# A change to a kernel

A Trainium2 kernel in raw Bass. Each change is traced through the code before it is run; then its result is given, and at the end why.

## The inputs

The reference program's inputs, by name, type and shape:

~~~text
x: float32 [1250, 512]
src: int32 [20000]
dst: int32 [20000]
edge_attr_512: float32 [20000, 512]
L0_gnn_Wq: float32 [512, 512]
L0_gnn_bq: float32 [512]
L0_gnn_Wr: float32 [512, 1536]
L0_gnn_br: float32 [512]
L0_gnn_Wk: float32 [512, 512]
L0_gnn_bk: float32 [512]
L0_gnn_Wv: float32 [512, 512]
L0_gnn_bv: float32 [512]
L0_gnn_Wo: float32 [512, 512]
L0_gnn_bo: float32 [512]
L0_gnn_gamma: float32 [512]
L0_gnn_beta: float32 [512]
L0_mix_w_qkv: float32 [512, 1536]
L0_mix_w_proj: float32 [512, 512]
L0_mix_b_proj: float32 [512]
L0_ffn_w_up: float32 [256, 512]
L0_ffn_w_down: float32 [512, 256]
~~~

## The kernel

This version passes the check below. Parts that the changes do not touch are left out, as marked.

~~~python
import numpy as np
import concourse.bass as bass
# ... lines 3 to 8 stand in the diff
ACT = mybir.ActivationFunctionType
AX = mybir.AxisListType
P = 128
N, D, E, H = 1250, 512, 20000, 8
DH = D // H
C = D // P
NT = -(-N // P)
NP = NT * P
NLAST = N - (NT - 1) * P
ET = -(-E // P)
ELAST = E - (ET - 1) * P
HW = DH + 1
ROW = H * HW
TROW = ROW + H
QROW = D + H
# ... lines 24 to 33 left out
def bc(ap, n):
    return ap.unsqueeze(len(ap.shape)).to_broadcast(list(ap.shape) + [n])
def layer(nc, x, src, dst, ef, Wq, bq, Wr, br, Wk, bk, Wv, bv, Wo, bo, gamma, beta,
          w_qkv, w_proj, b_proj, w_up, w_down, out):
    q_table = nc.dram_tensor("q_table", [NP, QROW], F32, kind="Internal").ap()
    kv_table = nc.dram_tensor("kv_table", [NP, 2 * D], F32, kind="Internal").ap()
    merge = [nc.dram_tensor(f"merge{i}", [NP, TROW], F32, kind="Internal").ap() for i in range(2)]
    top = ExitStack()
    with top:
        def keep(name, shape, dt=F32):
            return top.enter_context(nc.sbuf_tensor(name, shape, dt))
        ident = keep("ident", [P, P])
        xnT = keep("xnT", [P, C, NP])
# ... lines 47 to 53 stand in the diff
                return mid.enter_context(nc.sbuf_tensor(name, shape, dt))
# ... lines 55 to 67 stand in the diff
        def sem(name):
            return ctx.enter_context(nc.semaphore(name))
        raw = sb("raw", [P, C, D])
        raw2 = sb("raw2", [P, C, D])
        wr = sb("wr", [P, C, 3 * D])
        WkT = sb("WkT", [P, C, D])
        WvT = sb("WvT", [P, C, D])
        br_col = sb("br_col", [P, C])
        bkv = sb("bkv", [1, 2 * D])
        stats = sb("stats", [P, NT, 6])
# ... lines 78 to 84 stand in the diff
        ident_step, ones_set = sem("ident_step"), sem("ones_set")
# ... lines 86 to 92 stand in the diff
        @block.sync
        def _(sp):
            sp.wait_ge(x_clear, 1)
            sp.dma_start(res[:, 0:NT - 1, :], x[0:(NT - 1) * P, :].rearrange("(t p) d -> p t d", p=P)).then_inc(x_in, 16)
            sp.dma_start(res[0:NLAST, NT - 1, :], x[(NT - 1) * P:N, :]).then_inc(x_in, 16)
            for i, (w, _) in enumerate(weights):
# ... lines 99 to 102 left out
        def _(pool):
            pool.memset(ident[:, :], 0.0).then_inc(ident_step, 1)
            pool.memset(ones[:, :], 1.0).then_inc(ones_set, 1)
            pool.wait_ge(ident_step, 1)
            pool.affine_select(out=ident[:, :], in_=ident[:, :], compare_op=ALU.not_equal, fill=1.0, base=0,
                               pattern=[[-1, P]], channel_multiplier=1).then_inc(ident_step, 1)
        @block.vector
        def _(dve):
            dve.memset(res[:, NT - 1, :], 0.0).then_inc(x_clear, 1)
            dve.wait_ge(x_in, 32)
            for t in range(NT):
                dve.bn_stats(stats[:, t, :], res[:, t, :]).then_inc(stats_done, 1)
# ... lines 115 to 118 left out
            dve.tensor_scalar(std[:, :], mv[:, :, 1], LN_EPS, None, ALU.add).then_inc(var_eps, 1)
            dve.wait_ge(std_done, 1)
            dve.reciprocal(rstd[:, :], std[:, :]).then_inc(rstd_done, 1)
            dve.wait_ge(rstd_done, 1)
            for t in range(NT):
                if t >= 2:
# ... lines 125 to 130 stand in the diff
                dve.tensor_tensor(kv_bias[0:1, half * D:(half + 1) * D], banks[half][0:1, :],
                                  bkv[0:1, half * D:(half + 1) * D], ALU.add).then_inc(fold_copied, 1)
        @block.scalar
        def _(act):
            act.dma_start(wr[:, :, :], Wr.rearrange("(c p) i -> p c i", p=P)).then_inc(wr_in, 16)
            act.dma_start(br_col[:, :], br.rearrange("(c p) -> p c", p=P),
                              allow_slow_non_contiguous=True).then_inc(small_in, 16)
            act.dma_start(bkv[:, 0:D], bk.unsqueeze(0)).then_inc(small_in, 16)
            act.dma_start(bkv[:, D:2 * D], bv.unsqueeze(0)).then_inc(small_in, 16)
            act.wait_ge(var_eps, 1)
            act.activation(std[:, :], std[:, :], ACT.Sqrt).then_inc(std_done, 1)
            for k in range(4 * C + NT):
                act.wait_ge(turned, k + 1)
                bank = banks[k % 8][:, :].rearrange("p (c o) -> p c o", c=C)
                if k < 4 * C:
                    to = weights[k // C][1][:, :, (k % C) * P:(k % C + 1) * P]
                else:
                    to = xnT[:, :, (k - 4 * C) * P:(k - 4 * C + 1) * P]
                act.activation(to, bank, ACT.Copy).then_inc(copied, 1)
# ... lines 150 to 158 stand in the diff
            for k in range(4 * C + NT):
                if k >= 8:
                    pe.wait_ge(copied, k - 7)
                if k < 4 * C:
                    pe.wait_ge(w_in[k // C], 16)
                    source = raws[(k // C) % 2][:, k % C, :]
                else:
                    pe.wait_ge(xn_done, k - 4 * C + 1)
                    source = xn[:, (k - 4 * C) % 2, :]
                for c in range(C):
                    last = pe.transpose(banks[k % 8][:, c * P:(c + 1) * P], source[:, c * P:(c + 1) * P], ident[:, :])
# ... lines 170 to 172 left out
            for k in range(24):
                part, ic, half = k // 8, k // 2 % C, k % 2
                if k >= 8:
                    pe.wait_ge(fold_copied, k - 7)
                for rc in range(C):
                    last = pe.matmul(banks[k % 8][:, :], wr[:, rc, part * D + ic * P:part * D + (ic + 1) * P],
                                     (WkT, WvT)[half][:, rc, :], start=rc == 0, stop=rc == C - 1)
                last.then_inc(folded, 1)
            pe.wait_ge(small_in, 48)
            pe.wait_ge(fold_copied, 24)
            for half in range(2):
                for rc in range(C):
                    last = pe.matmul(banks[half][0:1, :], br_col[:, rc:rc + 1], (WkT, WvT)[half][:, rc, :],
                                     start=rc == 0, stop=rc == C - 1)
                last.then_inc(folded, 1)
def node_tables(nc, bq, q_table, kv_table, merge, xnT, ones, WqT, Mn, kv_bias, v2):
    with ExitStack() as ctx:
        def sb(name, shape, dt=F32):
            return ctx.enter_context(nc.sbuf_tensor(name, shape, dt))
        def sem(name):
            return ctx.enter_context(nc.semaphore(name))
# ... lines 194 to 197 left out
        empty = sb("empty", [P, TROW])
        banks = [ctx.enter_context(nc.psum_tensor(f"nbank{i}", [P, D], F32)) for i in range(5)]
        bq_in, done, empty_set, tables_out = sem("bq_in"), sem("done"), sem("empty_set"), sem("tables_out")
        q_copied, kv_copied, own_mul, own_sum, v2_copied = (
            sem("q_copied"), sem("kv_copied"), sem("own_mul"), sem("own_sum"), sem("v2_copied"))
        q_stored = [sem(f"q_stored{i}") for i in range(2)]
        kv_stored = [sem(f"kv_stored{i}") for i in range(2)]
        block = ctx.enter_context(nc.Block())
        @block.sync
        def _(sp):
            sp.dma_start(bq_row[:, :], bq.unsqueeze(0)).then_inc(bq_in, 16)
            for t in range(NT):
                sp.wait_ge(kv_copied, 2 * (t + 1))
                sp.dma_start(kv_table[t * P:(t + 1) * P, :], kv_out[:, t % 2, :]).then_inc(kv_stored[t % 2], 16)
                sp.wait_ge(own_sum, t + 1)
                sp.dma_start(q_table[t * P:(t + 1) * P, :], q_out[:, t % 2, :]).then_inc(q_stored[t % 2], 16)
# ... lines 214 to 217 left out
        def _(pool):
            pool.memset(empty[:, 0:ROW], 0.0).then_inc(empty_set, 1)
            pool.memset(empty[:, ROW:TROW], NEG).then_inc(empty_set, 1)
            pool.wait_ge(empty_set, 2)
            for i in range(2):
                for t in range(NT):
                    pool.dma_start(merge[i][t * P:(t + 1) * P, :], empty[:, :]).then_inc(tables_out, 16)
            pool.wait_ge(tables_out, 16 * 2 * NT)
        @block.tensor
        def _(pe):
            pe.wait_ge(bq_in, 16)
            for t in range(NT):
                for b in range(5):
# ... lines 231 to 239 left out
                    for c in range(C):
                        rhs = WqT[:, c, :] if b == 0 else Mn[:, (b - 1) // 2, c, ((b - 1) % 2) * D:((b - 1) % 2 + 1) * D]
# ... lines 242 to 248 left out
                    last.then_inc(done, 1)
        @block.scalar
        def _(act):
            for t in range(NT):
                act.wait_ge(done, 5 * t + 1)
                if t >= 2:
                    act.wait_ge(q_stored[t % 2], 16 * (t // 2))
                act.activation(q_out[:, t % 2, 0:D], banks[0][:, :], ACT.Copy).then_inc(q_copied, 1)
                if t >= 2:
                    act.wait_ge(kv_stored[t % 2], 16 * (t // 2))
                for half in range(2):
                    act.wait_ge(done, 5 * t + 2 + half)
                    act.activation(kv_out[:, t % 2, half * D:(half + 1) * D], banks[1 + half][:, :],
                                   ACT.Copy).then_inc(kv_copied, 1)
                act.wait_ge(done, 5 * t + 5)
                act.activation(v2[:, t, :], banks[4][:, :], ACT.Copy).then_inc(v2_copied, 1)
        @block.vector
        def _(dve):
            for t in range(NT):
                dve.wait_ge(done, 5 * t + 4)
# ... lines 269 to 271 left out
                dve.tensor_tensor(own[:, :], banks[3][:, :], q_out[:, t % 2, 0:D], ALU.mult).then_inc(own_mul, 1)
                dve.wait_ge(own_mul, t + 1)
                dve.tensor_reduce(q_out[:, t % 2, D:QROW], own[:, :].rearrange("p (h d) -> p h d", h=H),
                                  AX.X, ALU.add).then_inc(own_sum, 1)
def mix_branch(nc, w_qkv, w_proj, b_proj, xnT, ident, ones, res):
    with ExitStack() as ctx:
        def sb(name, shape, dt=F32):
            return ctx.enter_context(nc.sbuf_tensor(name, shape, dt))
        def sem(name):
            return ctx.enter_context(nc.semaphore(name))
# ... lines 282 to 297 left out
        w_in, wp_in = sem("w_in"), sem("wp_in")
        k_done, v_done, q_done = sem("k_done"), sem("v_done"), sem("q_done")
        low, exped, high = sem("low"), sem("exped"), sem("high")
        v_copied, v_ones, kv_added, kvd_zero, kvd_done = (
            sem("v_copied"), sem("v_ones"), sem("kv_added"), sem("kvd_zero"), sem("kvd_done"))
        y_done, z_eps, z_inv, y_scaled, y_turned, yT_copied, p_done, res_done = (
            sem("y_done"), sem("z_eps"), sem("z_inv"), sem("y_scaled"), sem("y_turned"), sem("yT_copied"),
            sem("p_done"), sem("res_done"))
# ... lines 306 to 308 left out
        def _(sp):
            sp.dma_start(w[:, :, :], w_qkv.rearrange("(c p) o -> p c o", p=P)).then_inc(w_in, 16)
            sp.dma_start(wp[:, :, :], w_proj.rearrange("(c p) o -> p c o", p=P)).then_inc(wp_in, 16)
            sp.dma_start(bp[:, :], b_proj.unsqueeze(0)).then_inc(wp_in, 16)
        @block.gpsimd
        def _(pool):
            pool.memset(v1[:, :, :, DH:HW], 1.0).then_inc(v_ones, 1)
            pool.memset(kvd[:, :, :], 0.0).then_inc(kvd_zero, 1)
        @block.vector
        def _(dve):
            for t in range(NT):
                dve.wait_ge(k_done, t + 1)
# ... lines 321 to 326 left out
                dve.scalar_tensor_tensor(kf[:, t % 2, :], kb[t % 2][:, :], 0.0, big[:, t % 2, :],
                                         ALU.max, ALU.add).then_inc(high, 1)
            for j, (c, n0, nn) in enumerate(QJ):
# ... lines 330 to 334 left out
                dve.scalar_tensor_tensor(qfT[:, c, n0:n0 + nn], kb[t % 2][:, 0:nn], 0.0, big[:, t % 2, 0:nn],
                                         ALU.max, ALU.add).then_inc(high, 1)
            dve.wait_ge(kv_added, NT)
            dve.wait_ge(kvd_zero, 1)
            for c in range(C):
                dve.tensor_copy(kvd[0:DH, c, 0:HW], kvb[c][0:DH, 0:HW]).then_inc(kvd_done, 1)
                dve.tensor_copy(kvd[DH:P, c, HW:PAIR], kvb[c][DH:P, HW:PAIR]).then_inc(kvd_done, 1)
            for t in range(NT):
# ... lines 343 to 345 left out
                for b in range(2):
                    heads = kb[b][:, 0:2 * PAIR].rearrange("p (h e) -> p h e", e=HW)
                    dve.tensor_scalar(z[:, 0, 4 * b:4 * b + 4], heads[:, :, DH], MIX_EPS, None,
                                      ALU.add).then_inc(z_eps, 1)
# ... lines 350 to 354 left out
                for b in range(2):
                    heads = kb[b][:, 0:2 * PAIR].rearrange("p (h e) -> p h e", e=HW)
                    dve.tensor_tensor(y[:, t % 2, b * 256:(b + 1) * 256].rearrange("p (h d) -> p h d", d=DH),
                                      heads[:, :, 0:DH], bc(z[:, 1, 4 * b:4 * b + 4], DH), ALU.mult).then_inc(y_scaled, 1)
                dve.wait_ge(p_done, t + 1)
                dve.tensor_tensor(res[:, t, :], vb[1][:, :], res[:, t, :], ALU.add).then_inc(res_done, 1)
        @block.scalar
        def _(act):
            for t in range(NT):
# ... lines 364 to 367 left out
                act.wait_ge(v_done, t + 1)
# ... lines 369 to 371 left out
                act.activation(v1[:, t % 2, :, 0:DH], vb[t % 2][:, :].rearrange("p (h d) -> p h d", h=H),
                               ACT.Copy).then_inc(v_copied, 1)
# ... lines 374 to 378 left out
            for t in range(NT):
# ... lines 380 to 382 left out
                act.activation(yT[:, t % 2, :], vb[0][:, :], ACT.Copy).then_inc(yT_copied, 1)
        @block.tensor
        def _(pe):
# ... lines 386 to 394 left out
            for t in range(NT):
                if t >= 2:
                    pe.wait_ge(high, t - 1)
                for c in range(C):
                    last = pe.matmul(kb[t % 2][:, :], xnT[:, c, t * P:(t + 1) * P], w[:, c, D:2 * D],
                                     start=c == 0, stop=c == C - 1)
                last.then_inc(k_done, 1)
                if t >= 2:
                    pe.wait_ge(v_copied, t - 1)
                for c in range(C):
                    last = pe.matmul(vb[t % 2][:, :], xnT[:, c, t * P:(t + 1) * P], w[:, c, 2 * D:3 * D],
                                     start=c == 0, stop=c == C - 1)
                last.then_inc(v_done, 1)
# ... lines 408 to 410 left out
            for j, (c, n0, nn) in enumerate(QJ):
                pe.wait_ge(high, NT + j - 1)
                for k in range(C):
                    last = pe.matmul(kb[(NT + j) % 2][:, 0:nn], w[:, k, c * P:(c + 1) * P], xnT[:, k, n0:n0 + nn],
# ... lines 415 to 420 left out
            for t in range(NT):
# ... lines 422 to 430 left out
                for c in range(C):
                    last = pe.transpose(vb[0][:, c * P:(c + 1) * P], y[:, t % 2, c * P:(c + 1) * P], ident[:, :])
                last.then_inc(y_turned, 1)
                pe.wait_ge(yT_copied, t + 1)
                if t >= 1:
                    pe.wait_ge(res_done, t)
# ... lines 437 to 443 stand in the diff
        def two(name, shape, dt=F32):
            return [sb(f"{name}{u}", shape, dt) for u in range(2)]
        def sem(name):
            return ctx.enter_context(nc.semaphore(name))
        ident16 = sb("ident16", [P, 4, P], BF16)
        pick = sb("pick", [3 * H, H, P], BF16)
# ... lines 450 to 459 stand in the diff
        count = sb("count", [P, 1])
        put_id = two("put_id", [P, 1], I32)
        kv = two("kv", [P, 2 * D])
        qc = two("qc", [P, QROW])
        old = two("old", [P, TROW])
        new = two("new", [P, TROW])
        score0 = sb("score_sum", [P, H])
        score = two("score", [P, H])
        rest = sb("rest", [P, 2, H])
# ... lines 469 to 476 stand in the diff
        psV = ctx.enter_context(nc.psum_tensor("psV", [P, D], F32))
        psB = ctx.enter_context(nc.psum_tensor("psB", [P, 2, D], F32))
        psS = ctx.enter_context(nc.psum_tensor("psS", [P, 2, D], F32))
        psA = ctx.enter_context(nc.psum_tensor("psA", [P, 2 * D], BF16))
        consts = sem("consts")
# ... lines 482 to 497 stand in the diff
        def over_tiles(eng, engine, body):
            body(0, 0, P)
            body(0, 1, P)
            with nc.Fori(1, J, engines=[engine]) as i:
                j = eng.snap(i)
                body(j, 0, P)
                body(j, 1, P)
            body(J, 0, ELAST)
        def later(j):
            return not (isinstance(j, int) and j == 0)
        def fixed(eng):
            eng.wait_ge(consts, 8)
        def value(eng, v):
            if not isinstance(v, int):
                v = eng.snap(v)
                eng.compute_val(v)
            return v
        @block.sync
        def _(sp):
            def load(j, u, r):
                t = 2 * j + u
                row, before_last, dmas = value(sp, t * P), value(sp, t - 1), value(sp, 16 * j)
                if later(j):
                    fixed(sp)
                    sp.wait_ge(putid_ready, before_last)
                    sp.wait_ge(kv_in[u], dmas)
                    sp.wait_ge(q_in[u], dmas)
                    sp.wait_ge(old_in[u], dmas)
                    sp.wait_ge(turned, before_last)
                sp.dma_start(src_id[u][0:r, :], src[bass.ds(row, r)].unsqueeze(1)).then_inc(ids_in[u], 16)
                sp.dma_start(dst_id[u][0:r, :], dst[bass.ds(row, r)].unsqueeze(1)).then_inc(ids_in[u], 16)
                sp.dma_start(dst_row[u][0:r, 0:r],
                             dst[bass.ds(row, r)].unsqueeze(0).to_broadcast([r, r])).then_inc(ids_in[u], 16)
                sp.dma_start(efs[u][0:r, :], ef[bass.ds(row, r), :]).then_inc(ef_in[u], 16)
            over_tiles(sp, mybir.EngineType.SP, load)
        @block.gpsimd
        def _(pool):
# ... lines 535 to 540 left out
            pool.affine_select(out=before[:, :], in_=before[:, :], compare_op=ALU.is_gt, fill=0.0, base=0,
                               pattern=[[-1, P]], channel_multiplier=1).then_inc(consts, 1)
            for part in range(3):
                pool.wait_ge(consts, 5 + part)
                pool.affine_select(out=pick[:, :, :], in_=pick[:, :, :], compare_op=ALU.not_equal, fill=1.0,
                                   base=-H * part, pattern=[[-1, H], [0, P]], channel_multiplier=1).then_inc(consts, 1)
# ... lines 547 to 567 stand in the diff
                    pool.wait_ge(v_added, before_last)
# ... lines 569 to 583 stand in the diff
        def _(act):
            def turn(j, u, r):
                t = 2 * j + u
# ... lines 587 to 605 stand in the diff
            with nc.Fori(1, J, engines=[mybir.EngineType.Activation]) as i:
                j = act.snap(i)
                turn(j, 0, P)
                rest_of(j - 1, 1, P)
                turn(j, 1, P)
                rest_of(j, 0, P)
            turn(J, 0, ELAST)
            rest_of(J - 1, 1, P)
            rest_of(J, 0, ELAST)
        @block.vector
        def _(dve):
# ... lines 617 to 626 stand in the diff
            def tile(j, u, r):
# ... lines 628 to 638 stand in the diff
                                  ALU.mult).then_inc(apart_ready, 1)
                dve.wait_ge(consts, 5)
                if not first:
                    dve.wait_ge(putid_ready, t)
                dve.tensor_tensor_reduce(out=junk[0:r, 0:r], in0=same[u][0:r, 0:r], in1=before[0:r, 0:r], scale=OOB,
                                         scalar=0.0, op0=ALU.mult, op1=ALU.add,
                                         accum_out=count[0:r, 0:1]).then_inc(counted, 1)
# ... lines 646 to 652 stand in the diff
                dve.wait_ge(k_added, t + 1)
                dve.wait_ge(q_in[u], 16 * (j + 1))
                dve.tensor_tensor(psK[0:r, :], psK[0:r, :], qc[u][0:r, 0:D], ALU.mult).then_inc(k_times_q, 1)
                dve.wait_ge(k_times_q, t + 1)
                dve.tensor_reduce(score0[0:r, :], psK[0:r, :].rearrange("p (h d) -> p h d", h=H), AX.X,
# ... lines 658 to 664 stand in the diff
                    dve.wait_ge(parts_turned, t)
                dve.tensor_copy(parts[0:r, 0:H], score[u][0:r, :]).then_inc(part_step, 1)
                dve.wait_ge(part_step, 4 * t + 1)
                dve.tensor_tensor(rest[0:r, 0, :], score[u][0:r, :], parts[0:r, 0:H], ALU.subtract).then_inc(part_step, 1)
                dve.wait_ge(part_step, 4 * t + 2)
                dve.tensor_copy(parts[0:r, H:2 * H], rest[0:r, 0, :]).then_inc(part_step, 1)
                dve.wait_ge(part_step, 4 * t + 3)
                dve.tensor_tensor(rest[0:r, 1, :], rest[0:r, 0, :], parts[0:r, H:2 * H], ALU.subtract).then_inc(part_step, 1)
                dve.wait_ge(part_step, 4 * t + 4)
                dve.tensor_copy(parts[0:r, 2 * H:3 * H], rest[0:r, 1, :]).then_inc(parts_ready, 1)
                dve.wait_ge(v_done, t + 1)
                dve.tensor_tensor(psV[0:r, :], psV[0:r, :], kv[u][0:r, D:2 * D], ALU.add).then_inc(v_added, 1)
                if not first:
                    merge_step(j if u == 1 else j - 1, 1 - u, P)
                dve.wait_ge(spread, t + 1)
                dve.tensor_reduce(top[u][0:r, :], psB[0:r, :, 0:4 * r].rearrange("p b (h e) -> p b h e", h=4), AX.X,
                                  ALU.max).then_inc(top_ready, 1)
# ... lines 682 to 699 stand in the diff
        def _(pe):
            def turn(j, u, r):
                t = 2 * j + u
                pe.wait_ge(ef_in[u], 16 * (j + 1))
                if not (isinstance(t, int) and t == 0):
                    pe.wait_ge(efT_ready, t)
                for c in range(C):
                    last = pe.transpose(psT[:, c * P:c * P + r], efs[u][0:r, c * P:(c + 1) * P], ident[0:r, 0:r])
# ... lines 708 to 714 stand in the diff
                for b in range(2):
# ... lines 716 to 737 stand in the diff
                pe.transpose(psA[0:3 * H, 0:r], parts[0:r, :], ident16[0:r, 0, 0:r]).then_inc(parts_turned, 1)
                if not first:
                    sum_step(j if u == 1 else j - 1, 1 - u, P)
                pe.wait_ge(partsT_ready, t + 1)
                pe.wait_ge(apart_ready, t + 1)
                if not first:
                    pe.wait_ge(top_ready, t)
# ... lines 745 to 755 left out
            with nc.Fori(1, J - 1, engines=[mybir.EngineType.PE]) as i:
                j = pe.snap(i)
                tile(j, 0, P, (j, 1, P))
                tile(j, 1, P, (j + 1, 0, P))
            tile(J - 1, 0, P, (J - 1, 1, P))
            tile(J - 1, 1, P, (J, 0, ELAST))
            tile(J, 0, ELAST, None)
            sum_step(J, 0, ELAST)
def gnn_end(nc, merge, bo, gamma, beta, ident, xnT, v2, WoT, res):
    with ExitStack() as ctx:
        def sb(name, shape, dt=F32):
            return ctx.enter_context(nc.sbuf_tensor(name, shape, dt))
        def sem(name):
            return ctx.enter_context(nc.semaphore(name))
        rows = sb("rows", [P, 2, 2, TROW])
# ... lines 771 to 773 left out
        part = sb("part", [P, 2, ROW])
        tot = sb("tot", [P, ROW])
# ... lines 776 to 780 left out
        col = sb("col", [P, 3, C])
# ... lines 782 to 784 left out
        banks = [ctx.enter_context(nc.psum_tensor(f"gbank{i}", [P, D], F32)) for i in range(4)]
        rows_in = [sem(f"rows_in{i}") for i in range(2)]
        col_in, step, dif_done, scl_done, g_done, g_turned, gT_done, o_done, oT_done, bn, sd_in, sd_out, norm, back, added = (
            sem(n) for n in ("col_in", "merge_link", "dif_done", "scl_done", "g_done", "g_turned", "gT_done", "o_done",
# ... lines 789 to 791 left out
        REAL = [(0, 512), (512, 512), (1024, N - 1024)]
        @block.sync
        def _(sp):
            for i, v in enumerate((bo, gamma, beta)):
                sp.dma_start(col[:, i, :], v.rearrange("(c p) -> p c", p=P),
                              allow_slow_non_contiguous=True).then_inc(col_in, 16)
            for t in range(NT):
                if t >= 2:
                    sp.wait_ge(g_done, t - 1)
                for i in range(2):
                    sp.dma_start(rows[:, t % 2, i, :], merge[i][t * P:(t + 1) * P, :]).then_inc(rows_in[t % 2], 16)
        @block.vector
        def _(dve):
# ... lines 805 to 809 left out
            for t in range(NT):
                a = rows[:, t % 2, :, :]
                dve.wait_ge(rows_in[t % 2], 32 * (t // 2 + 1))
                link(dve.tensor_tensor(nmax[:, :], a[:, 0, ROW:TROW], a[:, 1, ROW:TROW], ALU.max))
                for i in range(2):
                    last = dve.tensor_tensor(dif[:, i, :], a[:, i, ROW:TROW], nmax[:, :], ALU.subtract)
                    last.then_inc(dif_done, 1)
                dve.wait_ge(scl_done, t + 1)
                for i in range(2):
                    link(dve.tensor_tensor(part[:, i, :].rearrange("p (h e) -> p h e", e=HW),
# ... lines 820 to 833 left out
                dve.tensor_tensor(g[:, t % 2, :], g[:, t % 2, :], own[:, :], ALU.add).then_inc(g_done, 1)
                dve.wait_ge(g_done, t + 1)
            dve.wait_ge(col_in, 48)
            for j, (c, n0, nn) in enumerate(OJ):
                dve.wait_ge(o_done, j + 1)
                dve.scalar_tensor_tensor(oT[:, c, n0:n0 + nn], banks[j % 4][:, 0:nn], col[:, 0, c:c + 1],
                                         xnT[:, c, n0:n0 + nn], ALU.add, ALU.add).then_inc(oT_done, 1)
# ... lines 841 to 845 left out
            dve.tensor_scalar(sd[:, 0, :], mv[:, :, 1], LN_EPS, None, ALU.add).then_inc(sd_in, 1)
# ... lines 847 to 851 left out
            for c in range(C):
                dve.tensor_scalar(oT[:, c, :], oT[:, c, :], sd[:, 3, c:c + 1], sd[:, 2, c:c + 1], ALU.mult,
                                  ALU.add).then_inc(norm, 1)
            for t in range(NT):
                dve.wait_ge(back, t + 1)
                dve.tensor_tensor(res[:, t, :], banks[t % 4][:, :], res[:, t, :], ALU.add).then_inc(added, 1)
        @block.scalar
        def _(act):
            for t in range(NT):
                act.wait_ge(dif_done, 2 * (t + 1))
                act.activation(scl[:, :, :], dif[:, :, :], ACT.Exp, scale=SCALE).then_inc(scl_done, 1)
                act.wait_ge(g_turned, t + 1)
                act.activation(gT[:, :, t * P:(t + 1) * P], banks[t % 4][:, :].rearrange("p (c e) -> p c e", c=C),
                               ACT.Copy).then_inc(gT_done, 1)
# ... lines 866 to 891 left out
def ffn(nc, w_up, w_down, ident, res, out):
    with ExitStack() as ctx:
        def sb(name, shape, dt=F32):
            return ctx.enter_context(nc.sbuf_tensor(name, shape, dt))
        def sem(name):
            return ctx.enter_context(nc.semaphore(name))
# ... lines 898 to 905 left out
        sums = sb("sums", [P, 2])
# ... lines 907 to 911 left out
        xn = sb("fxn", [P, D])
# ... lines 913 to 925 left out
        py = [ctx.enter_context(nc.psum_tensor(f"py{i}", [P, D], F32)) for i in range(2)]
        w_in, cst, idb, step, total, sd_in, sd_out = (sem(n) for n in (
            "fw_in", "fcst", "fidb", "ffn_link", "w_total", "fsd_in", "fsd_out"))
        w_ready, w_turned, w_copied = sem("w_ready"), sem("fw_turned"), sem("fw_copied")
        x_ready, x_turned, xT_ready, h_done, h_ready, h_turned, hT_ready, y_done, y_ready = (sem(n) for n in (
            "fx_ready", "fx_turned", "fxT_ready", "fh_done", "fh_ready", "fh_turned", "fhT_ready", "fy_done", "fy_ready"))
        stored = [sem(f"stored{i}") for i in range(2)]
# ... lines 933 to 947 left out
        def _(dve):
# ... lines 949 to 953 left out
            dve.tensor_copy(ident_b[:, :], ident[:, :]).then_inc(idb, 1)
# ... lines 955 to 968 left out
            dve.tensor_scalar(sd[:, 0, :], mv[:, :, 1], LN_EPS, None, ALU.add).then_inc(sd_in, 1)
# ... lines 970 to 1113 left out
~~~

## The check

Each version is built for the chip and then run in the instruction-level simulator with its race detector on. The run must end, and the outputs must be finite and agree with the reference within bounds. A version can fail by a data race, a semaphore race, a deadlock, NaN or inf, wrong values, a read of memory that it has not written, or a refusal by the build. The simulator fills memory that was never written with NaN and refuses most reads of bytes that still belong to an earlier tile.

## Change 1, to the kernel above

~~~diff
--- before.py
+++ after.py
@@ -3,6 +3,7 @@
 from concourse import mybir
 from contextlib import ExitStack
 F32 = mybir.dt.float32
+F32R = mybir.dt.float32r
 BF16 = mybir.dt.bfloat16
 I32 = mybir.dt.int32
 ALU = mybir.AluOpType
@@ -47,7 +48,8 @@
         res = keep("res", [P, NT, D])
         v2 = keep("v2", [P, NT, D])
         WoT = keep("WoT", [P, C, D])
-        Me = keep("Me", [P, C, 2 * D])
+        Me_hi = keep("Me_hi", [P, C, 2 * D], F32R)
+        Me_lo = keep("Me_lo", [P, C, 2 * D], F32R)
         ones = keep("ones", [1, P])
         with ExitStack() as mid:
             def sb(name, shape, dt=F32):
@@ -55,13 +57,13 @@
             Mn = sb("Mn", [P, 2, C, 2 * D])
             WqT = sb("WqT", [P, C, D])
             kv_bias = sb("kv_bias", [1, 2 * D])
-            prepare(nc, x, Wq, bq, Wr, br, Wk, bk, Wv, bv, Wo, ident, ones, xnT, res, WqT, WoT, Me, Mn, kv_bias)
+            prepare(nc, x, Wq, bq, Wr, br, Wk, bk, Wv, bv, Wo, ident, ones, xnT, res, WqT, WoT, Me_hi, Me_lo, Mn, kv_bias, v2)
             node_tables(nc, bq, q_table, kv_table, merge, xnT, ones, WqT, Mn, kv_bias, v2)
         mix_branch(nc, w_qkv, w_proj, b_proj, xnT, ident, ones, res)
-        edges(nc, src, dst, ef, q_table, kv_table, merge, ident, Me)
+        edges(nc, src, dst, ef, q_table, kv_table, merge, ident, Me_hi, Me_lo)
         gnn_end(nc, merge, bo, gamma, beta, ident, xnT, v2, WoT, res)
         ffn(nc, w_up, w_down, ident, res, out)
-def prepare(nc, x, Wq, bq, Wr, br, Wk, bk, Wv, bv, Wo, ident, ones, xnT, res, WqT, WoT, Me, Mn, kv_bias):
+def prepare(nc, x, Wq, bq, Wr, br, Wk, bk, Wv, bv, Wo, ident, ones, xnT, res, WqT, WoT, Me_hi, Me_lo, Mn, kv_bias, v2):
     with ExitStack() as ctx:
         def sb(name, shape, dt=F32):
             return ctx.enter_context(nc.sbuf_tensor(name, shape, dt))
@@ -78,7 +80,7 @@
         mv = sb("mv", [P, NT, 2])
         std = sb("std", [P, NT])
         rstd = sb("rstd", [P, NT])
-        xn = sb("xn", [P, 2, D])
+        xn = v2[:, 0:2, :]
         banks = [ctx.enter_context(nc.psum_tensor(f"bank{i}", [P, D], F32)) for i in range(8)]
         x_clear, x_in, w_in = sem("x_clear"), sem("x_in"), [sem(f"w_in{i}") for i in range(4)]
         wr_in, small_in = sem("wr_in"), sem("small_in")
@@ -86,7 +88,7 @@
         stats_done, mv_done, var_eps, std_done, rstd_done, xn_done = (
             sem("stats_done"), sem("mv_done"), sem("var_eps"), sem("std_done"), sem("rstd_done"), sem("xn_done"))
         turned, copied = sem("turned"), sem("copied")
-        folded, fold_copied = sem("folded"), sem("fold_copied")
+        folded, fold_copied, hi_ready = sem("folded"), sem("fold_copied"), sem("hi_ready")
         block = ctx.enter_context(nc.Block())
         raws = [raw, raw2]
         weights = [(Wk, WkT), (Wv, WvT), (Wq, WqT), (Wo, WoT)]
@@ -125,6 +127,11 @@
                     dve.wait_ge(turned, 4 * C + t - 1)
                 dve.tensor_scalar(xn[:, t % 2, :], res[:, t, :], mv[:, t, 0:1], rstd[:, t:t + 1],
                                   ALU.subtract, ALU.mult).then_inc(xn_done, 1)
+            for k in range(16, 24):
+                ic, half = k // 2 % C, k % 2
+                dve.wait_ge(hi_ready, k - 15)
+                dve.tensor_tensor(Me_lo[:, ic, half * D:(half + 1) * D], banks[k % 8][:, :],
+                                  Me_hi[:, ic, half * D:(half + 1) * D].bitcast(F32), ALU.subtract).then_inc(fold_copied, 1)
             dve.wait_ge(small_in, 48)
             for half in range(2):
                 dve.wait_ge(folded, 24 + half + 1)
@@ -150,9 +157,11 @@
             for k in range(24):
                 act.wait_ge(folded, k + 1)
                 part, ic, half = k // 8, k // 2 % C, k % 2
-                to = (Me[:, ic, half * D:(half + 1) * D] if part == 2
-                      else Mn[:, part, ic, half * D:(half + 1) * D])
-                act.activation(to, banks[k % 8][:, :], ACT.Copy).then_inc(fold_copied, 1)
+                if part == 2:
+                    act.activation(Me_hi[:, ic, half * D:(half + 1) * D], banks[k % 8][:, :], ACT.Copy).then_inc(hi_ready, 1)
+                else:
+                    act.activation(Mn[:, part, ic, half * D:(half + 1) * D], banks[k % 8][:, :],
+                                   ACT.Copy).then_inc(fold_copied, 1)
         @block.tensor
         def _(pe):
             pe.wait_ge(ident_step, 2)
@@ -437,7 +446,7 @@
                 for c in range(C):
                     pe.matmul(vb[1][:, :], yT[:, t % 2, c * P:(c + 1) * P], wp[:, c, :], start=c == 0, stop=False)
                 pe.matmul(vb[1][:, :], ones[:, :], bp[:, :], start=False, stop=True).then_inc(p_done, 1)
-def edges(nc, src, dst, ef, q_table, kv_table, merge, ident, Me):
+def edges(nc, src, dst, ef, q_table, kv_table, merge, ident, Me_hi, Me_lo):
     with ExitStack() as ctx:
         def sb(name, shape, dt=F32):
             return ctx.enter_context(nc.sbuf_tensor(name, shape, dt))
@@ -450,10 +459,11 @@
         before = sb("before", [P, P])
         efs = two("efs", [P, D])
         efT = two("efT", [P, C, P])
+        efT_hi = two("efT_hi", [P, C, P], F32R)
+        efT_lo = two("efT_lo", [P, C, P], F32R)
         src_id = two("src_id", [P, 1], I32)
         dst_id = two("dst_id", [P, 1], I32)
         dst_row = two("dst_row", [P, P], I32)
-        dst_f = two("dst_f", [P, 1])
         same = two("same", [P, P])
         apart = two("apart", [P, P], BF16)
         junk = sb("junk", [P, P])
@@ -469,8 +479,8 @@
         parts = sb("parts", [P, 3 * H], BF16)
         partsT = sb("partsT", [3 * H, P], BF16)
         top = two("top", [P, H])
-        diff = two("diff", [P, 3 * H])
-        expd = two("expd", [P, 3 * H])
+        diff = two("diff", [P, 2 * H])
+        expd = two("expd", [P, 2 * H])
         wv = two("wv", [P, H, HW])
         psT = ctx.enter_context(nc.psum_tensor("psT", [P, D], F32))
         psK = ctx.enter_context(nc.psum_tensor("psK", [P, D], F32))
@@ -482,16 +492,17 @@
         ids_in, ef_in, kv_in, q_in, old_in, put = ([sem(f"{n}{u}") for u in range(2)] for n in
                                                    ("ids_in", "ef_in", "kv_in", "q_in", "old_in", "put"))
         turned, efT_ready, k_done, v_done = sem("ef_turned"), sem("efT_ready"), sem("k_edges"), sem("v_edges")
-        dstf_ready, same_ready, apart_ready, counted, putid_ready = (
-            sem("dstf_ready"), sem("same_ready"), sem("apart_ready"), sem("counted"), sem("putid_ready"))
+        same_ready, apart_ready, counted, putid_ready = (
+            sem("same_ready"), sem("apart_ready"), sem("counted"), sem("putid_ready"))
         k_added, k_times_q, k_summed, score_ready = (
             sem("k_added"), sem("k_times_q"), sem("k_summed"), sem("score_ready"))
         part_step, parts_ready, parts_turned, partsT_ready, spread = (
             sem("part_step"), sem("parts_ready"), sem("parts_turned"), sem("partsT_ready"), sem("spread"))
-        v_added, top_ready, newmax_ready, diff_step, diff_ready, exp_ready = (
-            sem("v_added"), sem("top_ready"), sem("newmax_ready"), sem("diff_step"), sem("diff_ready"), sem("exp_ready"))
-        wv_ready, summed, sum_scaled, old_scaled, new_ready = (
-            sem("wv_ready"), sem("summed"), sem("sum_scaled"), sem("old_scaled"), sem("new_ready"))
+        v_added, top_ready, newmax_ready, diff_ready, exp_ready = (
+            sem("v_added"), sem("top_ready"), sem("newmax_ready"), sem("diff_ready"), sem("exp_ready"))
+        efT_hi_ready, efT_lo_ready, wv_front, wv_back = (
+            sem("efT_hi_ready"), sem("efT_lo_ready"), sem("wv_front"), sem("wv_back"))
+        summed, old_scaled, new_ready = sem("summed"), sem("old_scaled"), sem("new_ready")
         block = ctx.enter_context(nc.Block())
         J = ET // 2
         assert ET % 2 == 1 and ELAST == 32
@@ -547,21 +558,16 @@
             def fetch(out, table, ids, r, done):
                 pool.indirect_dma_start(out=out[0:r, :], out_offset=None, in_=table[:, :],
                                         in_offset=bass.IndirectOffsetOnAxis(ap=ids[0:r, 0:1], axis=0)).then_inc(done, 16)
-            def store(tp, u, r):
-                pool.wait_ge(exp_ready, tp)
-                pool.tensor_tensor(old[u][0:r, 0:ROW].rearrange("p (h e) -> p h e", e=HW),
-                                   old[u][0:r, 0:ROW].rearrange("p (h e) -> p h e", e=HW),
-                                   bc(expd[u][0:r, H:2 * H], HW), ALU.mult).then_inc(old_scaled, 1)
-                fixed(pool)
-                pool.wait_ge(new_ready, tp)
-                pool.wait_ge(putid_ready, tp)
-                pool.indirect_dma_start(out=merge[u][:, :], out_offset=bass.IndirectOffsetOnAxis(ap=put_id[u][0:r, 0:1], axis=0),
-                                        in_=new[u][0:r, :], in_offset=None, bounds_check=N - 1,
-                                        oob_is_err=False).then_inc(put[u], 16)
-            def move(j, u, r):
-                t = 2 * j + u
-                ids, dmas = value(pool, 48 * (j + 1)), value(pool, 16 * j)
-                now, before_last = value(pool, t), value(pool, t - 1)
+            def low_part(t, j, u, r):
+                pool.wait_ge(efT_ready, value(pool, t + 1))
+                pool.wait_ge(efT_hi_ready, value(pool, t + 1))
+                if later(j):
+                    pool.wait_ge(v_done, value(pool, t - 1))
+                pool.tensor_tensor(efT_lo[u][:, :, 0:r], efT[u][:, :, 0:r], efT_hi[u][:, :, 0:r].bitcast(F32),
+                                   ALU.subtract).then_inc(efT_lo_ready, 1)
+            def fetch_edges(t, j, u, r):
+                ids = value(pool, 48 * (j + 1))
+                before_last = value(pool, t - 1)
                 fixed(pool)
                 pool.wait_ge(ids_in[u], ids)
                 if later(j):
@@ -569,15 +575,49 @@
                     pool.wait_ge(score_ready, before_last)
                 fetch(kv[u], kv_table, src_id[u], r, kv_in[u])
                 fetch(qc[u], q_table, dst_id[u], r, q_in[u])
+            def fetch_old(j, u, r):
                 if later(j):
+                    dmas = value(pool, 16 * j)
                     fixed(pool)
                     pool.wait_ge(put[u], dmas)
                 fetch(old[u], merge[u], dst_id[u], r, old_in[u])
-                if isinstance(t, int) and t == 0:
-                    return
-                store(now, 1 - u, P)
-            over_tiles(pool, mybir.EngineType.Pool, move)
-            store(ET, 0, ELAST)
+            def store(t, u, r):
+                done = value(pool, t + 1)
+                fixed(pool)
+                pool.wait_ge(new_ready, done)
+                pool.wait_ge(putid_ready, done)
+                pool.indirect_dma_start(out=merge[u][:, :], out_offset=bass.IndirectOffsetOnAxis(ap=put_id[u][0:r, 0:1], axis=0),
+                                        in_=new[u][0:r, :], in_offset=None, bounds_check=N - 1,
+                                        oob_is_err=False).then_inc(put[u], 16)
+            def scale_old(t, u, r):
+                pool.wait_ge(exp_ready, value(pool, t + 1))
+                pool.tensor_tensor(old[u][0:r, 0:ROW].rearrange("p (h e) -> p h e", e=HW),
+                                   old[u][0:r, 0:ROW].rearrange("p (h e) -> p h e", e=HW),
+                                   bc(expd[u][0:r, H:2 * H], HW), ALU.mult).then_inc(old_scaled, 1)
+            def move(j, u, r, ahead):
+                t = 2 * j + u
+                if ahead is not None:
+                    ja, ua, ra = ahead
+                    low_part(t + 1, ja, ua, ra)
+                    fetch_edges(t + 1, ja, ua, ra)
+                if not (isinstance(t, int) and t == 0):
+                    store(t - 1, 1 - u, P)
+                scale_old(t, u, r)
+                if ahead is not None:
+                    fetch_old(ja, ua, ra)
+            low_part(0, 0, 0, P)
+            fetch_edges(0, 0, 0, P)
+            fetch_old(0, 0, P)
+            move(0, 0, P, (0, 1, P))
+            move(0, 1, P, (1, 0, P))
+            with nc.Fori(1, J - 1, engines=[mybir.EngineType.Pool]) as i:
+                j = pool.snap(i)
+                move(j, 0, P, (j, 1, P))
+                move(j, 1, P, (j + 1, 0, P))
+            move(J - 1, 0, P, (J - 1, 1, P))
+            move(J - 1, 1, P, (J, 0, ELAST))
+            move(J, 0, ELAST, None)
+            store(2 * J, 0, ELAST)
             pool.wait_ge(put[0], 16 * (J + 1))
             pool.wait_ge(put[1], 16 * J)
         @block.scalar
@@ -587,19 +627,35 @@
                 act.wait_ge(turned, t + 1)
                 if later(j):
                     act.wait_ge(v_done, t - 1)
-                act.activation(efT[u][:, :, 0:r], psT[:, :].rearrange("p (c e) -> p c e", c=C)[:, :, 0:r],
-                               ACT.Copy).then_inc(efT_ready, 1)
-            def rest_of(j, u, r):
+                turned_ef = psT[:, :].rearrange("p (c e) -> p c e", c=C)[:, :, 0:r]
+                act.activation(efT_hi[u][:, :, 0:r], turned_ef, ACT.Copy).then_inc(efT_hi_ready, 1)
+                if later(j):
+                    act.wait_ge(efT_lo_ready, t - 1)
+                act.activation(efT[u][:, :, 0:r], turned_ef, ACT.Copy).then_inc(efT_ready, 1)
+            def spread_parts(j, u, r):
                 t = 2 * j + u
                 act.wait_ge(parts_turned, t + 1)
                 if not (isinstance(t, int) and t == 0):
                     act.wait_ge(spread, t)
                 act.activation(partsT[:, 0:r], psA[0:3 * H, 0:r], ACT.Copy).then_inc(partsT_ready, 1)
-                act.wait_ge(diff_ready, t + 1)
+            def weights(j, u, r):
+                t = 2 * j + u
+                act.wait_ge(diff_ready, 2 * (t + 1))
                 if later(j):
-                    act.wait_ge(new_ready, t - 1)
                     act.wait_ge(old_scaled, t - 1)
+                    act.wait_ge(wv_front, t - 1)
                 act.activation(expd[u][0:r, :], diff[u][0:r, :], ACT.Exp, scale=SCALE).then_inc(exp_ready, 1)
+                act.wait_ge(exp_ready, t + 1)
+                act.wait_ge(v_added, t + 1)
+                if later(j):
+                    act.wait_ge(summed, t - 1)
+                act.activation(wv[u][0:r, :, DH:HW], expd[u][0:r, 0:H].unsqueeze(2), ACT.Copy).then_inc(wv_back, 1)
+                for h in range(4, H):
+                    act.activation(wv[u][0:r, h, 0:DH], psV[0:r, h * DH:(h + 1) * DH], ACT.Copy,
+                                   scale=expd[u][0:r, h:h + 1]).then_inc(wv_back, 1)
+            def rest_of(j, u, r):
+                spread_parts(j, u, r)
+                weights(j, u, r)
             turn(0, 0, P)
             turn(0, 1, P)
             rest_of(0, 0, P)
@@ -617,10 +673,6 @@
             def merge_step(j, u, r):
                 t = 2 * j + u
                 dve.wait_ge(summed, t + 1)
-                sums = psS[0:r, :, 0:4 * HW].rearrange("p b (h e) -> p b h e", e=HW)
-                dve.tensor_tensor(sums, sums, bc(expd[u][0:r, 2 * H:3 * H].rearrange("p (b h) -> p b h", b=2), HW),
-                                  ALU.mult).then_inc(sum_scaled, 1)
-                dve.wait_ge(sum_scaled, t + 1)
                 dve.wait_ge(old_scaled, t + 1)
                 dve.tensor_tensor(new[u][0:r, 0:ROW].rearrange("p (b e) -> p b e", b=2), psS[0:r, :, 0:4 * HW],
                                   old[u][0:r, 0:ROW].rearrange("p (b e) -> p b e", b=2), ALU.add).then_inc(new_ready, 1)
@@ -628,11 +680,9 @@
                 t = 2 * j + u
                 first = isinstance(t, int) and t == 0
                 dve.wait_ge(ids_in[u], 48 * (j + 1))
-                dve.tensor_copy(dst_f[u][0:r, :], dst_id[u][0:r, :]).then_inc(dstf_ready, 1)
-                dve.wait_ge(dstf_ready, t + 1)
                 if later(j):
                     dve.wait_ge(summed, t - 1)
-                dve.tensor_scalar(same[u][0:r, 0:r], dst_row[u][0:r, 0:r], dst_f[u][0:r, 0:1], None,
+                dve.tensor_scalar(same[u][0:r, 0:r], dst_row[u][0:r, 0:r], dst_id[u][0:r, 0:1], None,
                                   ALU.is_equal).then_inc(same_ready, 1)
                 dve.wait_ge(same_ready, t + 1)
                 dve.tensor_scalar(apart[u][0:r, 0:r], same[u][0:r, 0:r], -1.0, -NEG, ALU.add,
@@ -646,7 +696,7 @@
                 dve.wait_ge(counted, t + 1)
                 if later(j):
                     dve.wait_ge(put[u], 16 * j)
-                dve.tensor_tensor(put_id[u][0:r, :], count[0:r, :], dst_f[u][0:r, :], ALU.add).then_inc(putid_ready, 1)
+                dve.tensor_tensor(put_id[u][0:r, :], count[0:r, :], dst_id[u][0:r, :], ALU.add).then_inc(putid_ready, 1)
                 dve.wait_ge(k_done, t + 1)
                 dve.wait_ge(kv_in[u], 16 * (j + 1))
                 dve.tensor_tensor(psK[0:r, :], psK[0:r, :], kv[u][0:r, 0:D], ALU.add).then_inc(k_added, 1)
@@ -658,7 +708,7 @@
                                   ALU.add).then_inc(k_summed, 1)
                 dve.wait_ge(k_summed, t + 1)
                 if later(j):
-                    dve.wait_ge(diff_ready, t - 1)
+                    dve.wait_ge(diff_ready, 2 * (t - 1))
                 dve.tensor_tensor(score[u][0:r, :], score0[0:r, :], qc[u][0:r, D:QROW], ALU.add).then_inc(score_ready, 1)
                 dve.wait_ge(score_ready, t + 1)
                 if not first:
@@ -682,18 +732,14 @@
                 dve.wait_ge(top_ready, t + 1)
                 dve.wait_ge(old_in[u], 16 * (j + 1))
                 dve.tensor_tensor(new[u][0:r, ROW:TROW], old[u][0:r, ROW:TROW], top[u][0:r, :], ALU.max).then_inc(newmax_ready, 1)
-                dve.tensor_tensor(diff[u][0:r, 0:H], score[u][0:r, :], top[u][0:r, :], ALU.subtract).then_inc(diff_step, 1)
                 dve.wait_ge(newmax_ready, t + 1)
+                dve.tensor_tensor(diff[u][0:r, 0:H], score[u][0:r, :], new[u][0:r, ROW:TROW], ALU.subtract).then_inc(diff_ready, 1)
                 dve.tensor_tensor(diff[u][0:r, H:2 * H], old[u][0:r, ROW:TROW], new[u][0:r, ROW:TROW],
-                                  ALU.subtract).then_inc(diff_step, 1)
-                dve.wait_ge(diff_step, 2 * (t + 1))
-                dve.tensor_tensor(diff[u][0:r, 2 * H:3 * H], top[u][0:r, :], new[u][0:r, ROW:TROW],
                                   ALU.subtract).then_inc(diff_ready, 1)
                 dve.wait_ge(exp_ready, t + 1)
                 dve.wait_ge(v_added, t + 1)
-                dve.tensor_tensor(wv[u][0:r, :, 0:DH], psV[0:r, :].rearrange("p (h d) -> p h d", h=H),
-                                  bc(expd[u][0:r, 0:H], DH), ALU.mult).then_inc(wv_ready, 1)
-                dve.tensor_copy(wv[u][0:r, :, DH:HW], expd[u][0:r, 0:H].unsqueeze(2)).then_inc(wv_ready, 1)
+                dve.tensor_tensor(wv[u][0:r, 0:4, 0:DH], psV[0:r, 0:4 * DH].rearrange("p (h d) -> p h d", h=4),
+                                  bc(expd[u][0:r, 0:4], DH), ALU.mult).then_inc(wv_front, 1)
             over_tiles(dve, mybir.EngineType.DVE, tile)
             merge_step(J, 0, ELAST)
         @block.tensor
@@ -708,7 +754,8 @@
                 last.then_inc(turned, 1)
             def sum_step(j, u, r):
                 t = 2 * j + u
-                pe.wait_ge(wv_ready, 2 * (t + 1))
+                pe.wait_ge(wv_front, t + 1)
+                pe.wait_ge(wv_back, 5 * (t + 1))
                 pe.wait_ge(same_ready, t + 1)
                 if not (isinstance(t, int) and t == 0):
                     pe.wait_ge(new_ready, t)
@@ -716,22 +763,27 @@
                     last = pe.matmul(psS[0:r, b, 0:4 * HW], same[u][0:r, 0:r], wv[u][0:r, 4 * b:4 * b + 4, :],
                                      start=True, stop=True)
                 last.then_inc(summed, 1)
+            def product(out, u, col):
+                for c in range(C):
+                    pe.matmul(out[:, :], efT_hi[u][:, c, :], Me_hi[:, c, col:col + D], start=c == 0, stop=False)
+                    pe.matmul(out[:, :], efT_hi[u][:, c, :], Me_lo[:, c, col:col + D], start=False, stop=False)
+                    last = pe.matmul(out[:, :], efT_lo[u][:, c, :], Me_hi[:, c, col:col + D],
+                                     start=False, stop=c == C - 1)
+                return last
             def tile(j, u, r, ahead):
                 t = 2 * j + u
                 first = isinstance(t, int) and t == 0
                 if ahead is not None:
                     turn(*ahead)
-                pe.wait_ge(efT_ready, t + 1)
+                pe.wait_ge(efT_hi_ready, t + 1)
+                pe.wait_ge(efT_lo_ready, t + 1)
                 if not first:
                     pe.wait_ge(k_summed, t)
-                for c in range(C):
-                    last = pe.matmul(psK[0:r, :], efT[u][:, c, 0:r], Me[:, c, 0:D], start=c == 0, stop=c == C - 1)
-                last.then_inc(k_done, 1)
+                product(psK, u, 0).then_inc(k_done, 1)
                 if not first:
-                    pe.wait_ge(wv_ready, 2 * t)
-                for c in range(C):
-                    last = pe.matmul(psV[0:r, :], efT[u][:, c, 0:r], Me[:, c, D:2 * D], start=c == 0, stop=c == C - 1)
-                last.then_inc(v_done, 1)
+                    pe.wait_ge(wv_front, t)
+                    pe.wait_ge(wv_back, 5 * t)
+                product(psV, u, D).then_inc(v_done, 1)
                 pe.wait_ge(parts_ready, t + 1)
                 if not first:
                     pe.wait_ge(partsT_ready, t)
~~~

### Trace

1. The hunks in order.
 - `F32R` is added.
 - `Me` becomes `Me_hi` and `Me_lo` (float32r); signatures follow.
 - `xn` becomes `v2[:, 0:2, :]`; `hi_ready` is added.
 - In `prepare`, DVE writes `Me_lo` and ACT writes `Me_hi`.
 - In `edges`, `efT_hi`/`efT_lo` are added, `dst_f` is dropped, and `diff`/`expd` shrink to 2H.
 - Semaphores change: `wv_front`, `wv_back`, `efT_hi_ready`, `efT_lo_ready` are new, and `diff_ready` counts two per tile.
 - Pool is reordered into `low_part`, `fetch_edges`, `store`, `scale_old`, `fetch_old`.
 - ACT writes the sum column and heads 4..7 of `wv`.
 - DVE loses the `psS` scaling, normalises by the new maximum, and writes heads 0..3.
 - PE runs `product`, twelve matmuls each into `psK` and `psV`.

2. Space in `prepare`, bytes per partition. Kept: 512 + 3·20480 + 8192 + 32768 + 512 = 103424. Middle: 32768 + 8192 + 4096 = 45056. Local: four of 8192, 24576, 4096 and about 512 of small tensors = 61952. The sum is 210432. The Trainium skill, on SBUF, gives 224 KiB less 16 KiB, or about 208 KiB. It fits by about 2400 bytes, thanks to the removed `xn`. `ffn` grows by 16 KiB, but its allocations are left out, so its total cannot be formed.

3. Can `xn` on `v2` clash? `v2` is otherwise first written in `node_tables`, by `act.activation(v2[:, t, :]...)`. That follows `done` from PE, whose transposes of `xn` come earlier in its program and were awaited through `turned` and `copied`. No overlap remains.

4. Does `fold_copied` become ambiguous? ACT gives increments 1..16, DVE 17..24. DVE at k=16 needs `hi_ready` 1, which ACT raises after its k=15 copy. PE at k=16 waits 9 and at k=23 waits 16, both met by ACT alone. The bias matmuls wait 24. ACT's read of `banks[k % 8]` ends before DVE's read through `hi_ready`, so the two never share the bank at once. `Me_lo` reads one PSUM and one SBUF operand, legal on DVE.

5. Operands. `dst_id` is int32 used as a [P, 1] scalar; ids below 1250 are exact in fp32. `efT_lo` on Pool has SBUF operands only. Every float32r matmul input is written under a float32r name: ACT for the hi parts, DVE and Pool for the lo parts. `product` always uses 128 columns. At t=156 only columns 0:32 are fresh; columns 32:128 hold tile 154, written and finite, and their output rows are not read.

6. Turn buffers. At t=2 ACT waits `v_done` 1 and overwrites `efT_hi[0]`. Pool's `low_part(0)` read it too, but PE could raise `v_done` 1 only after `efT_lo_ready` 1, so that read is over. `efT[0]` has its own wait `efT_lo_ready` 1. `low_part(2)` waits `v_done` 1 before writing `efT_lo[0]`. PE's next write of `psT` waits `efT_ready`, raised by the second of ACT's two in-order copies.

7. Pool order and cycles. First trip: `low_part(1)`, `fetch_edges(1)`, `scale_old(0)`, `fetch_old(1)`. Then move(1): `low_part(2)` needs ACT turn(2), which needs PE turn(2) at the head of tile(1) and `v_done` 1. `store(0)` waits `new_ready` 1, from DVE inside tile(1); that needs `summed` 1 and `old_scaled` 1, both already reachable. DVE tile(2) waits `put0` 16, issued in move(1). A middle trip t=40 has the same shape: low_part(41) needs only turn(41), ahead of rest_of(40) on ACT. The end: j runs 1..76, then 77 and 78; `put0` gets 79 stores and `put1` 78, matching the final waits. No cycle appears.

8. `fetch_old(t+1)` overwrites `old[1-u]`, last read by `merge_step(t-1)`; `store(t-1)` awaited `new_ready` t first. It also awaits `put` of the same table, so the gather sees landed rows. `new[u]` is guarded by DVE's existing `put[u]` wait.

9. Counts. `diff_ready` reaches 2(t+1), matching ACT; DVE's guard uses 2(t-1). `wv_back` gets 1 + 4 per tile, matching 5(t+1). Values: weights exp(score - new max) summed directly, and old scaled by exp(old - new), equal the earlier formula, with exponents never positive. `expd[u]` reuse waits for `old_scaled` and `wv_front`; ACT's own reads are ordered through PE's `wv_back` wait before the next `v_done`.

10. Who reads `psV`? DVE, after `exp_ready` t+1 and `v_added` t+1, reads `psV[0:r, 0:4 * DH]`, columns 0..255. ACT, after the same two waits, writes the 8-element column, then reads `psV[0:r, h * DH:(h + 1) * DH]` for h = 4..7, columns 256..511. `psV` is [128, 512] fp32, so both halves lie in one 2 KiB bank and in the same quadrants. Does any wait put one engine after the other? ACT waits `exp_ready`, `v_added` and `summed` t-1; DVE waits `exp_ready` and `v_added`. Neither waits `wv_front` or `wv_back` of this tile. At t=0 the gates are `exp_ready` 1 and `v_added` 1 for both, and every later tile repeats this.

11. Are two reads harmless? The Trainium skill, on PSUM, states that any two different engines on one bank and quadrant at once collide, ScalarE read with VectorE read included, even at disjoint columns. DVE's read spans 256 elements, several hundred nanoseconds. ACT reaches its first head after one small copy, so the overlap is likely in time as well as unordered. Step 4's pair is ordered; this one is not.

12. Weighing. Space, cycles, counts and stale reads close. The remaining fault is the unordered pair of reads on `psV`'s bank, present from the first tile. The forecast is a PSUM bank conflict; the doubt is whether the detector counts two reads as one.

Verdict before the run: it fails with a data race (chance of passing: 50 in 100).

### Result

The version failed with a data race.

~~~text
PsumBankConflict: PSUM bank conflict (core 0): Activation READ(psV) and the earlier DVE READ(psV) both use PSUM bank 2, partitions 0-31, and nothing orders them: the earlier instruction is DVE instruction #195 and engine Activation is only synchronized with DVE instructions through #194.
Prior Instruction I-2341 : DVE TensorTensor wait:S[v_added]>=1 out=[dt.float32@wv0_set:[[520, 128], [65, 4], [1, 64]]] in=[dt.float32@psV_set:[[512, 128], [1, 256]], dt.float32@expd0_set:[[16, 128], [1, 4], [0, 64]]] op=AluOpType.mult  update:S[wv_front]++1
Current Instruction I-2193 : ACT Activation out=[dt.float32@wv0_set+260:[[520, 128], [1, 64]]] in=[dt.float32@psV_set+256:[[512, 128], [1, 64]], 0, dt.float32@expd0_set+4:[[16, 128], [1, 1]], 0] func=ActivationFunctionType.Copy  update:S[wv_back]++1
~~~

## Trying a fix

Steps 10 and 11 found this pair: I-2341, DVE instruction #195, reads `psV` columns 0..255; ACT's I-2193 reads head 4 at offset 256. ACT is synchronized only through #194. ACT must await this tile's `wv_front`, raised by that DVE read, before its head loop.

~~~diff
--- before.py
+++ after.py
@@ -651,4 +651,5 @@
                     act.wait_ge(summed, t - 1)
                 act.activation(wv[u][0:r, :, DH:HW], expd[u][0:r, 0:H].unsqueeze(2), ACT.Copy).then_inc(wv_back, 1)
+                act.wait_ge(wv_front, t + 1)
                 for h in range(4, H):
                     act.activation(wv[u][0:r, h, 0:DH], psV[0:r, h * DH:(h + 1) * DH], ACT.Copy,
~~~

The wait counts one `wv_front` per tile and orders all four ACT reads after DVE's read. DVE raises it after `exp_ready`, which ACT has already issued, so no cycle forms. PE still awaits both halves before rewriting `psV`. No space or increments are added. The remaining risk is a fault in later tiles or in left-out lines, hidden because the run stopped at the first tile; a pass is still likely. Chance of passing: 80 in 100.

The patched version passed the check.

The pass confirms that the added wait closes the reported pair and that no later fault of the checked kinds appears in this run; the patched version was not run on a chip. It cures the fault and keeps the split, giving up only the overlap of the two engines' `psV` reads. "ACT must await" is too strong: DVE waiting for ACT's heads would also order them. The older `act.wait_ge(wv_front, t - 1)` is now redundant.

## Why change 1 failed

The rule is in the Trainium skill on PSUM: two engines on one bank and quadrant need an order, reads included, and disjoint columns do not help. Before the change DVE alone read `psV` to form `wv`, so one queue held that read. By that page a chip would be harmed whenever the reads overlap: error 1004 and mostly wrong data for colliding readers (not run).

The trace in hindsight. Steps 10 and 11 decided it, and they hold: they named the two readers, the shared bank, the missing wait for the current tile, and the rule that covers reads.

The result settles the doubt in step 12: the detector does report two reads. The patched version keeps the `v2` alias, the float32r split and the Pool order, and it passed, so the check also accepts what steps 2 to 9 closed. The `ffn` space rested on left-out lines, as step 2 said; the patched version was built with the same allocations, which settles it too.

To carry over. When two of TensorE, ScalarE and VectorE use one PSUM bank, check that waits order them wherever they share a quadrant of it, even if both only read and their columns are disjoint.
